# A change to a kernel

A Trainium2 kernel in raw Bass. Each change is traced through the code before it is run; then its result is given, and at the end why.

## The inputs

The reference program's inputs, by name, type and shape:

~~~text
L0_attn_hidden_states: float32 [1, 2048, 128]
L0_attn_Wi: float32 [128, 128]
L0_attn_Wg: float32 [128, 128]
L0_attn_Wo: float32 [128, 128]
L0_attn_A_diag: float32 [128]
L0_attn_B_param: float32 [128, 128, 2]
L0_attn_C_param: float32 [128, 128, 2]
L0_attn_D: float32 [128]
L0_attn_dt: float32 [128]
L0_attn_norm_weight: float32 [128]
L0_ffn_Wg: float32 [128, 128]
L0_ffn_bg: float32 [128]
L0_ffn_We: float32 [8, 128, 128]
L0_ffn_be: float32 [8, 128]
L1_attn_W_qkv: float32 [128, 384]
L1_attn_b_qkv: float32 [384]
L1_attn_W_o: float32 [128, 128]
L1_attn_b_o: float32 [128]
L1_ffn_Wqkv: float32 [6, 128, 3072]
L1_ffn_q_scale: float32 [6, 64]
L1_ffn_k_scale: float32 [6, 64]
L1_ffn_Wo: float32 [6, 1024, 128]
L1_ffn_ln_g: float32 [6, 128]
L1_ffn_ln_b: float32 [6, 128]
L1_ffn_W1: float32 [6, 128, 682]
L1_ffn_b1: float32 [6, 682]
L1_ffn_W2: float32 [6, 341, 128]
L1_ffn_b2: float32 [6, 128]
~~~

## The kernel

This version passes the check below. Parts that the changes do not touch are left out, as marked.

~~~python
import concourse.bass as bass
import concourse.mybir as mybir
from contextlib import ExitStack
fp32, bf16, u32 = mybir.dt.float32, mybir.dt.bfloat16, mybir.dt.uint32
ACT = mybir.ActivationFunctionType
ALU = mybir.AluOpType
AX = mybir.AxisListType
P = 128
T = 2048
TILES = T // P
BT = 512
BLOCKS = T // BT
DEPTH = 6
HEADS, DH = 16, 64
INNER = HEADS * DH
GROUPS = 4
GW = 4 * DH
WINDOW = 32
PREV = WINDOW
QC = 64
KC = QC + PREV
# ... lines 22 to 26 left out
KPROD = 8 * len(PRODUCTS)
CONSTS = (("ident", P), ("ones32", P), ("ones_mean", P), ("mask", 2 * 4 * KC), ("causal", 2 * P), ("iota8", 8),
# ... lines 29 to 35 left out
def normalise_and_transpose(nc, r, sem, k, to, to_first):
    with nc.Block() as block:
        @block.vector
        def _(dve):
# ... lines 40 to 47 left out
            for t in range(TILES):
                dve.tensor_scalar(r.x_norm[:, t, :], r.x[:, t, :], r.moments[:, t, 0:1], r.rstd[:, t:t + 1],
                                  ALU.subtract, ALU.mult).then_inc(sem.x_normed, 1)
        @block.scalar
        def _(act):
            act.wait_ge(sem.aggregated, (k + 1) * TILES)
            act.activation(r.std[:, :], r.moments[:, :, 1], ACT.Sqrt, bias=r.eps[:, 0:1]).then_inc(sem.std_ready, 1)
            for q in range(TILES // 4):
                act.wait_ge(sem.x_transposed, k * 4 + q + 1)
                act.copy(to[:, to_first + q * BT:to_first + (q + 1) * BT], r.banks[q][:, :]).then_inc(sem.x_copied, 1)
        @block.tensor
        def _(pe):
            for t in range(TILES):
                pe.wait_ge(sem.x_normed, k * TILES + t + 1)
                mm = pe.transpose(r.banks[t // 4][:, (t % 4) * P:(t % 4 + 1) * P], r.x_norm[:, t, :], r.ident[:, :])
                if t % 4 == 3:
                    mm.then_inc(sem.x_transposed, 1)
def oscillators(nc, r, sem):
# ... lines 66 to 68 left out
    with nc.Block() as block:
# ... lines 70 to 79 left out
        def _(pool):
            pool.wait_ge(sem.coefs_ready, 6)
            k = 0
            for s in range(r.N_POW - 1):
                m = r.powers[:, s, :]
                nxt = r.powers[:, s + 1, :]
                pool.tensor_tensor(r.pw_tmp[:, 0:1], m[:, 2:3], m[:, 3:4], ALU.mult).then_inc(sem.powered, 1)
                pool.tensor_tensor(r.pw_tmp[:, 1:2], m[:, 0:1], m[:, 1:2], ALU.add).then_inc(sem.powered, 1)
                pool.tensor_tensor(r.pw_tmp[:, 2:4], m[:, 0:2], m[:, 0:2], ALU.mult).then_inc(sem.powered, 1)
# ... lines 89 to 91 left out
                pool.tensor_scalar(nxt[:, 2:4], m[:, 2:4], r.pw_tmp[:, 1:2], None, ALU.mult).then_inc(sem.powered, 1)
# ... lines 93 to 95 left out
        def _(pe):
            pe.wait_ge(sem.wA_loaded, 80)
            for i in range(3):
                mm = pe.transpose(banks[4][:, i * P:(i + 1) * P], r.wA[:, i, :], r.ident[:, :])
            mm.then_inc(sem.wA_turned, 1)
            pe.wait_ge(sem.bc_split, 4)
            for i in range(4):
                mm = pe.transpose(banks[5][:, i * P:(i + 1) * P], r.bc[:, i, :], r.ident[:, :])
            mm.then_inc(sem.wA_turned, 1)
# ... lines 105 to 172 left out
        def _(dve):
# ... lines 174 to 183 left out
            link(dve.tensor_scalar(ct[:, 2:3], ca[:, 0:1], 0.0, co[:, 2:3], ALU.max, ALU.mult))
            link(dve.tensor_scalar(ct[:, 3:4], ct[:, 2:3], co[:, 2:3], 1.0, ALU.mult, ALU.add))
            link(dve.reciprocal(co[:, 0:1], ct[:, 3:4]))
            dve.tensor_scalar(co[:, 3:4], co[:, 0:1], co[:, 2:3], None, ALU.mult).then_inc(sem.coefs_ready, 1)
            dve.tensor_scalar(co[:, 1:2], ct[:, 2:3], co[:, 0:1], -1.0, ALU.mult, ALU.mult).then_inc(sem.coefs_ready, 1)
            dve.tensor_copy(r.powers[:, 0, 0:1], co[:, 0:1]).then_inc(sem.coefs_ready, 1)
            dve.tensor_copy(r.powers[:, 0, 1:2], co[:, 0:1]).then_inc(sem.coefs_ready, 1)
            dve.tensor_scalar(r.powers[:, 0, 2:3], ct[:, 2:3], co[:, 0:1], -1.0, ALU.mult, ALU.mult).then_inc(sem.coefs_ready, 1)
            dve.tensor_scalar(r.powers[:, 0, 3:4], co[:, 0:1], co[:, 2:3], None, ALU.mult).then_inc(sem.coefs_ready, 1)
            dve.tensor_scalar(r.diag_d[:, :], r.ident[:, :], ca[:, 2:3], None, ALU.mult).then_inc(sem.diag_ready, 1)
# ... lines 194 to 202 left out
            def run(z, y, counter, keep):
                with dve.Fori(0, ST // 4) as j4:
                    for i in range(4):
# ... lines 206 to 209 left out
                        dve.scalar_tensor_tensor(r.drive[:, :, :], y_old, co[:, 1:2], now, ALU.mult, ALU.add).then_inc(counter, 1)
                        dve.wait_ge(counter, done + 1)
                        dve.scalar_tensor_tensor(z, z, co[:, 0:1], r.drive[:, :, :], ALU.mult, ALU.add).then_inc(counter, 1)
                        dve.wait_ge(counter, done + 2)
                        dve.scalar_tensor_tensor(y, z, co[:, 2:3], y_old, ALU.mult, ALU.add).then_inc(counter, 1)
# ... lines 215 to 223 left out
            for s in range(r.LOG_CH):
# ... lines 225 to 229 left out
                dve.scalar_tensor_tensor(dst[:, 0, :, d:CH], zs, g[:, 0:1], src[:, 0, :, d:CH], ALU.mult, ALU.add).then_inc(sem.doubled, 1)
                dve.scalar_tensor_tensor(dst[:, 1, :, d:CH], zs, g[:, 3:4], src[:, 1, :, d:CH], ALU.mult, ALU.add).then_inc(sem.doubled, 1)
                k2 += 3
                dve.wait_ge(sem.doubled, k2)
                dve.scalar_tensor_tensor(dst[:, 0, :, d:CH], ysrc, g[:, 2:3], dst[:, 0, :, d:CH], ALU.mult, ALU.add).then_inc(sem.doubled, 1)
                dve.scalar_tensor_tensor(dst[:, 1, :, d:CH], ysrc, g[:, 1:2], dst[:, 1, :, d:CH], ALU.mult, ALU.add).then_inc(sem.doubled, 1)
# ... lines 236 to 244 left out
            for t in range(TILES + 2):
                if t < TILES:
# ... lines 247 to 249 left out
                    dve.tensor_tensor(r.silu[:, :], banks[t % 4][:, P:2 * P], r.sig[:, t % 2, :], ALU.mult).then_inc(sem.silu_ready, 1)
                    dve.wait_ge(sem.silu_ready, t + 1)
                    dve.tensor_tensor(r.gated[:, t % 2, :], banks[t % 4][:, 0:P], r.silu[:, :], ALU.mult).then_inc(sem.o_gated, 1)
# ... lines 253 to 256 left out
    with nc.Block() as block:
# ... lines 258 to 261 left out
        def _(dve):
# ... lines 263 to 265 left out
            for t in range(TILES):
                dve.scalar_tensor_tensor(r.x[:, t, :], r.a_out[:, t, :], r.rstd[:, t:t + 1], r.x[:, t, :], ALU.mult, ALU.add)
def experts(nc, r, sem):
    hT, banks = r.hT, r.banks
    with nc.Block() as block:
# ... lines 271 to 277 left out
        def _(pe):
            pe.wait_ge(sem.wB_loaded, 64)
            for t in range(TILES):
# ... lines 281 to 288 left out
                for h in range(2):
                    bank = banks[2 + 2 * (t % 2) + h]
                    pe.matmul(bank[:, :], hT[:, tok], r.wexp[:, 4 * h:4 * h + 4, :].rearrange("p e f -> p (e f)"), start=True, stop=False)
                    mm = pe.matmul(bank[:, :], r.ones_row[0:1, :], r.row_be[0:1, h * BT:(h + 1) * BT], start=False, stop=True)
                mm.then_inc(sem.experts_made, 1)
        @block.vector
        def _(dve):
            for t in range(TILES + 1):
                if t < TILES:
# ... lines 298 to 303 left out
                    dve.tensor_scalar(r.top_neg[:, p, :], r.top8[:, p, 0:1], -1.0, None, ALU.mult).then_inc(sem.top_neg, 1)
# ... lines 305 to 315 left out
                    dve.tensor_scalar(r.select[:, p, :], r.iota8[:, :], r.expert_f[:, p, :], r.top_p[:, p, :], ALU.is_equal, ALU.mult
# ... lines 317 to 342 left out
def causal_projections(nc, r, sem):
    hT, banks = r.hT, r.banks
    with nc.Block() as block:
# ... lines 346 to 360 left out
        def _(pe):
# ... lines 362 to 366 left out
            for t in range(TILES):
# ... lines 368 to 371 left out
                mm = pe.matmul(bank[:, (t % 4) * P:(t % 4 + 1) * P], r.ones_row[0:1, :], r.row_bv[0:1, :], start=False, stop=True)
                if t % 4 == 3:
                    mm.then_inc(sem.vC_made, 1)
        @block.vector
        def _(dve):
            dve.wait_ge(sem.wC_loaded, 96)
            for s in range(2):
                for b in range(BLOCKS):
                    dve.wait_ge(sem.qkC_made, s * BLOCKS + b + 1)
                    dve.tensor_scalar(r.qkf[:, s, b * BT:(b + 1) * BT], banks[4 * s + b][:, :], r.cols_bqk[:, s:s + 1],
                                      8 ** -0.5 if s == 0 else 1.0, ALU.add, ALU.mult).then_inc(sem.qkC_read, 1)
# ... lines 383 to 412 left out
def causal_attention(nc, r, sem):
# ... lines 414 to 421 left out
    def at(n, per_group, k):
        return n * per_group + (k + PRIMED)
    def first_query(b, kt):
        return max(0, kt - 4 * b) * P
    with nc.Block() as block:
        @block.sync
        def _(sp):
            def load(m):
                heads = bass.ds(m * NH, NH)
                for s, to in ((0, r.q_next), (1, r.k_next)):
                    sp.dma_start(to[0:KPROD, :, :], r.d_stack[s, heads].rearrange("h i d t -> (i d) h t")).then_inc(sem.stack_loaded, 16)
# ... lines 433 to 444 left out
        def _(pe):
            def maxima(m, i):
# ... lines 447 to 454 left out
                mm = pe.matmul(bank[:, 0:keys], r.q_next[0:KPROD, a, qt * P:(qt + 1) * P], r.k_next[0:KPROD, a, kb * BT:kb * BT + keys],
                               start=True, stop=not diag, skip_group_check=True)
                if diag:
                    mm = pe.matmul(bank[:, keys - P:keys], r.ident_bf[:, :], r.causal_bf[:, 0, :], start=False, stop=True, skip_group_check=True)
                mm.then_inc(sem.max_scored, 1)
# ... lines 460 to 464 left out
            def weights(n, i):
# ... lines 466 to 471 left out
                for h in range(2):
# ... lines 473 to 475 left out
                    mm = pe.matmul(bank[:, q0:BT], r.k_now[0:KPROD + 3, a, kt * P:(kt + 1) * P], r.q_now[0:KPROD + 3, a, b * BT + q0:(b + 1) * BT],
                                   start=True, stop=not diag, skip_group_check=True)
                    if diag:
                        mm = pe.matmul(bank[:, q0:q0 + P], r.ident_bf[:, :], r.causal_bf[:, 1, :], start=False, stop=True, skip_group_check=True)
                mm.then_inc(sem.weights_scored, 1)
            def values(n, i):
# ... lines 482 to 486 left out
                for h in range(2):
                    a = 2 * pair + h
                    mm = pe.matmul(acc[32 * a:32 * a + 32, q0:BT], r.v_now[:, kt, a, :], r.weights[:, i % 2, h, q0:BT],
                                   start=kt == 0, stop=kt == 4 * b + 3, skip_group_check=True)
                mm.then_inc(sem.valued, 1)
            def turn_outputs(n, b):
                pe.wait_ge(sem.acc_copied, at(n, BLOCKS, b + 1))
                pe.wait_ge(sem.outputs_taken, at(n, BLOCKS, b))
                for j in range(4):
                    mm = pe.transpose(misc[:, j * P:(j + 1) * P], r.acc_sb[:, j * P:(j + 1) * P], r.ident[:, :])
                mm.then_inc(sem.outputs_turned, 1)
# ... lines 498 to 539 left out
        def _(dve):
# ... lines 541 to 545 left out
            def finish_maxima(m):
# ... lines 547 to 550 left out
                dve.tensor_scalar(r.neg_max_c[:, 0:NH * TILES], r.max_c[:, :], -1.0, None, ALU.mult).then_inc(sem.max_ready_c, 1)
# ... lines 552 to 573 left out
            def take_outputs(n, b):
# ... lines 575 to 578 left out
                for j in range(4):
                    o = dve.tensor_tensor(r.attn_tok[:, 4 * b + j, bass.ds(n * 4 * 8, 32)].rearrange("p (a d) -> p a d", d=8),
                                          v[:, j, :, 0:8], r.inv_den[:, j, :].unsqueeze(2).to_broadcast([P, NH, 8]), ALU.mult)
# ... lines 582 to 622 left out
                    pe.matmul(banks[2 + u % 2][:, 0:P], r.aC_T[:, u % 2, :], r.woC[:, :], start=True, stop=False)
                    pe.matmul(banks[2 + u % 2][:, 0:P], r.ones_row[0:1, :], r.row_bo[0:1, :], start=False, stop=True).then_inc(sem.c_out, 1)
        @block.scalar
        def _(act):
            for t in range(TILES):
                act.wait_ge(sem.aC_turned, t + 1)
                if t >= 2:
                    act.wait_ge(sem.c_out, t - 1)
                act.copy(r.aC_T[:, t % 2, :], banks[t % 2][:, 0:P]).then_inc(sem.aC_copied, 1)
        @block.vector
        def _(dve):
            for t in range(TILES):
                dve.wait_ge(sem.c_out, t + 1)
                dve.tensor_tensor(r.x[:, t, :], r.x[:, t, :], banks[2 + t % 2][:, 0:P], ALU.add).then_inc(sem.c_added, 1)
def windowed_attention(nc, L, r, sem):
    ys, raw_q, raw_k, squares = r.ys, r.raw_q, r.raw_k, r.squares
    work, scores, pt_ps, out_ps = r.work_ps, r.scores_ps, r.pt_ps, r.out_ps
    def at(n, per_block, b, k):
        return n * (BLOCKS * per_block) + (b * per_block + k + PRIMED)
    PLACED = 16 * 12
    def exists(c, last):
        return c < BLOCKS or not last
    def run(engine, heads):
        first_blocks, _ = heads(L * GROUPS, 0, False)
        first_blocks()
        with engine.Fori(0, GROUPS - 1) as g:
            _, step = heads(L * GROUPS + g, g, False)
            for b in range(BLOCKS):
                step(b)
        _, step = heads(L * GROUPS + (GROUPS - 1), GROUPS - 1, True)
        for b in range(BLOCKS):
            step(b)
# ... lines 655 to 668 stand in the diff
        def _(sp):
            base = r.d_tab.rearrange("p (a n) -> p a n", a=4)
            for twice in range(2):
                sp.dma_start(r.tab_q[:, 2 * twice:2 * twice + 2, :], base[:, 0:2, PREV:]).then_inc(sem.tables_loaded, 16)
                sp.dma_start(r.tab_k[:, 2 * twice:2 * twice + 2, :], base[:, 2:4, :]).then_inc(sem.tables_loaded, 16)
            lay = bass.ds(L, 1)
            sp.dma_start(r.wo[:, :, :], r.d_wo[lay].rearrange("l (c p) n -> p (l c) n", p=P)).then_inc(sem.ffn_loaded, 16)
            sp.dma_start(r.w1[:, :], r.d_w1[lay].rearrange("l p n -> p (l n)")).then_inc(sem.ffn_loaded, 16)
            sp.dma_start(r.w2[:, 0:2, :], r.d_w2[lay, 0:2 * P].rearrange("l (c p) n -> p (l c) n", p=P)).then_inc(sem.ffn_loaded, 16)
            sp.dma_start(r.w2[0:INNER2 - 2 * P, 2, :], r.d_w2[lay, 2 * P:INNER2].rearrange("l p n -> p (l n)")).then_inc(sem.ffn_loaded, 16)
            def load_weights(n, g):
                sp.wait_ge(sem.weights_copied, n * 3 + PRIMED)
                for s in range(3):
                    sp.dma_start(r.w_stage[:, s, :],
                                 r.d_wqkv[lay, :, bass.ds(g * GW + s * INNER, GW)].rearrange("l p n -> p (l n)")
                                 ).then_inc(sem.weights_loaded, 16)
            load_weights(L * GROUPS, 0)
            place_heads(sp, L * GROUPS, 0)
            with sp.Fori(0, GROUPS - 1) as g:
                n = L * GROUPS + g
                load_weights(n + 1, g + 1)
                for b in range(BLOCKS):
                    place_heads(sp, n, b + 1)
            for b in range(BLOCKS - 1):
                place_heads(sp, L * GROUPS + (GROUPS - 1), b + 1)
        @block.tensor
        def _(pe):
            def heads(n, g, last):
                def project(c):
                    tokens = slice(PREV + c % BLOCKS * BT, PREV + (c % BLOCKS + 1) * BT)
                    if c % BLOCKS == 0:
                        pe.wait_ge(sem.weights_copied, (n + c // BLOCKS) * 3 + (2 + PRIMED))
                    for u in range(4):
                        if u < 2:
                            pe.wait_ge(sem.norm_read, at(n, 2, c, 0))
                        else:
# ... lines 705 to 726 stand in the diff
                            pe.wait_ge(sem.qk_read, at(n, 4, b, s + 3))
                        else:
                            pe.wait_ge(sem.v_read, at(n, 4, b - 1, s + 3))
                        pe.wait_ge(sem.squares_summed, at(n, 2, b, s + 1))
                        pe.matmul(work[s][:, :], r.ones32[:, :], squares[:, 2 * s, :], start=True, stop=True
                                  ).then_inc(sem.norm_made, 1)
                def score(b):
                    pe.wait_ge(sem.placed, at(n, PLACED, b, PLACED))
                    for u in range(4):
                        hp, jh = u // 2, u % 2
                        bank = scores[u]
                        pe.matmul(bank[:, 0:4 * KC], r.ident_bf[:, :], r.mask_bf[:, 0 if b == 0 and jh == 0 else 1, :],
                                  start=True, stop=False, skip_group_check=True)
                        for jj in range(2):
                            for odd in range(2):
                                c = 4 * jh + 2 * jj + odd
                                mm = pe.matmul(bank[64 * odd:64 * odd + 64, jj * 2 * KC:(jj + 1) * 2 * KC],
                                               r.q_pair[:, hp, c * QC:(c + 1) * QC],
                                               r.k_pair[:, hp, :, c * QC:c * QC + KC],
                                               start=False, stop=True, skip_group_check=True)
                        mm.then_inc(sem.scored, 1)
                def turn(b, a):
                    pe.wait_ge(sem.normalised, at(n, 4, b, a + 1))
                    if b or a:
                        pe.wait_ge(sem.turned_copied, at(n, 4, b, a))
                    else:
                        pe.wait_ge(sem.turned_copied, at(n, 4, 0, 0))
                    for j in range(4):
                        mm = pe.transpose(pt_ps[0:KC, j * P:(j + 1) * P], r.probs[:, a, j * KC:(j + 1) * KC], r.ident[:, :])
                    mm.then_inc(sem.turned, 1)
                def attend(b, a):
                    pe.wait_ge(sem.turned_copied, at(n, 4, b, a + 1))
                    if a % 2 == 0:
                        pe.wait_ge(sem.out_copied, at(n, 2, b, a // 2))
                    hp, jh = a // 2, a % 2
                    for jj in range(2):
                        for odd in range(2):
                            c = 4 * jh + 2 * jj + odd
                            for hh in range(2):
                                first = (2 * jj + hh) * P + odd * QC
                                head = 2 * hp + hh
                                mm = pe.matmul(out_ps[64 * hh:64 * hh + 64, c * QC:(c + 1) * QC],
                                               r.v_win[0:KC, b % 2, c, head * DH:(head + 1) * DH],
                                               r.turned_sb[0:KC, a % 2, first:first + QC],
                                               start=True, stop=True)
                    mm.then_inc(sem.attended, 1)
                def first_blocks():
# ... lines 774 to 794 stand in the diff
        def _(act):
            act.preload_act_table_set("natural_log_exp_and_others")
            def heads(n, g, last):
                def copy_raw(b, u):
                    if u == 0:
                        act.wait_ge(sem.multiplied, at(n, 8, b, 0))
                        act.wait_ge(sem.tail_copied, at(n, 1, b, 0))
                    act.wait_ge(sem.qk_made, at(n, 4, b, u + 1))
                    to = raw_q[:, u, :] if u < 2 else raw_k[:, u - 2, PREV:]
                    act.copy(to, work[u % 2][:, :]).then_inc(sem.qk_read, 1)
                def square(b, u):
                    act.wait_ge(sem.qk_read, at(n, 4, b, u + 1))
                    src = raw_q[:, u, :] if u < 2 else raw_k[:, u - 2, PREV:]
                    act.activation(squares[:, u, :], src, ACT.Square).then_inc(sem.squared, 1)
                def copy_v(b, v):
                    act.wait_ge(sem.v_made, at(n, 4, b, v + 1))
                    act.copy(r.v_win[0:KC, b % 2, 2 * v:2 * v + 2, :].rearrange("p c n -> p (c n)"),
                             work[v % 2][0:KC, :]).then_inc(sem.v_read, 1)
                def inverse_norms(b):
                    act.wait_ge(sem.rotated, at(n, 4, b, 0))
                    act.wait_ge(sem.norm_tail_copied, at(n, 1, b, 0))
                    to = (r.inv_q[:, :], r.inv_k[:, PREV:])
                    for s in range(2):
                        act.wait_ge(sem.norm_made, at(n, 2, b, s + 1))
                        act.activation(to[s], work[s][:, :], ACT.Ln, bias=r.tiny[:, 0:1],
                                       scale=float(2 ** 20)).then_inc(sem.norm_read, 1)
                    for s in range(2):
                        act.wait_ge(sem.norm_read, at(n, 2, b, s + 1))
                        act.activation(to[s], to[s], ACT.Exp, bias=r.half_shift[:, 0:1], scale=-0.5
                                       ).then_inc(sem.inverted_norms, 1)
                def exponentials(b, a):
                    act.wait_ge(sem.neg_max_ready, at(n, 4, b, a + 1))
                    for j in range(4):
                        e = act.activation(r.probs[:, a, j * KC:(j + 1) * KC], scores[a][:, j * KC:(j + 1) * KC], ACT.Exp,
                                           bias=r.neg_max[:, a, j:j + 1], scale=QK_SCALE,
                                           accum_out=r.sums[:, a, j:j + 1])
                    e.then_inc(sem.exponentiated, 1)
                def copy_out(b, pair):
                    act.wait_ge(sem.attended, at(n, 4, b, 2 * pair + 2))
                    act.copy(r.attn[:, bass.ds(g * 2 + pair, 1), b * BT:(b + 1) * BT].rearrange("p c n -> p (c n)"),
                             out_ps[:, :]).then_inc(sem.out_copied, 1)
                def first_blocks():
                    for u in range(4):
                        copy_raw(0, u)
                    for u in range(4):
                        square(0, u)
                    inverse_norms(0)
                    for u in range(4):
                        copy_raw(1, u)
                    for v in range(4):
                        copy_v(0, v)
                    for u in range(4):
                        square(1, u)
                    inverse_norms(1)
                def step(b):
                    for a in range(4):
                        exponentials(b, a)
                        if exists(b + 2, last):
                            copy_raw(b + 2, a)
                    if exists(b + 2, last):
# ... lines 855 to 863 stand in the diff
                return first_blocks, step
            run(act, heads)
        @block.vector
        def _(dve):
            dve.memset(raw_k[:, :, 0:PREV], 0.0).then_inc(sem.tables_ready, 1)
            dve.memset(r.inv_k[:, 0:PREV], 0.0).then_inc(sem.tables_ready, 1)
            dve.memset(r.k_pair[:, :, :, :], 0.0).then_inc(sem.tables_ready, 1)
            lay = bass.ds(L, 1)
            dve.wait_ge(sem.tables_loaded, L * 64 + 64)
            for s, col in enumerate((0, 1, 1, 0)):
                dve.tensor_scalar(r.tab_q[:, s, :], r.tab_q[:, s, :], r.qk_scale[:, lay, col], None, ALU.mult
                                  ).then_inc(sem.tables_ready, 1)
                dve.tensor_scalar(r.tab_k[:, s, :], r.tab_k[:, s, :], r.qk_scale[:, lay, 2 + col], None, ALU.mult
                                  ).then_inc(sem.tables_ready, 1)
            dve.wait_ge(sem.tables_ready, L * 11 + 11)
            def heads(n, g, last):
                def take_weights(m):
                    dve.wait_ge(sem.weights_loaded, m * 48 + 48)
                    dve.wait_ge(sem.qk_read, at(m, 4, 0, 0))
                    for s in range(2):
                        dve.tensor_copy(r.w_qk[:, 2 * s:2 * s + 2, :].rearrange("p h (a d) -> p h a d", a=4),
                                        r.w_stage[:, s, :].rearrange("p (a h d) -> p h a d", a=4, h=2)
                                        ).then_inc(sem.weights_copied, 1)
                def take_v_weights(m):
                    dve.wait_ge(sem.v_read, at(m, 4, 0, 0))
                    dve.tensor_copy(r.w_v[:, :], r.w_stage[:, 2, :]).then_inc(sem.weights_copied, 1)
                def multiply(b, steps):
                    for step in steps:
                        s, plane = step % 4, (0, 1, 1, 0)[step % 4]
                        if step == 0:
                            dve.wait_ge(sem.summed, at(n, 4, b, 0))
                            dve.wait_ge(sem.rotated, at(n, 4, b, 0))
                        if step < 4:
                            dve.wait_ge(sem.qk_read, at(n, 4, b, plane + 1))
                            dve.tensor_tensor(r.prod_q[:, s, :], raw_q[:, plane, :], r.tab_q[:, s, :], ALU.mult
                                              ).then_inc(sem.multiplied, 1)
                        else:
                            if step == 4:
                                dve.wait_ge(sem.tail_copied, at(n, 1, b, 0))
                            dve.wait_ge(sem.qk_read, at(n, 4, b, plane + 3))
                            dve.tensor_tensor(r.prod_k[:, s, :], raw_k[:, plane, :], r.tab_k[:, s, :], ALU.mult
                                              ).then_inc(sem.multiplied, 1)
                def finish_rotation(b, half):
                    if half == 0:
# ... lines 908 to 921 stand in the diff
                                      AX.X, ALU.max).then_inc(sem.max_ready, 1)
                    dve.wait_ge(sem.max_ready, at(n, 4, b, a + 1))
                    dve.tensor_scalar(r.neg_max[:, a, :], r.row_max[:, a, :], -QK_SCALE, None, ALU.mult
                                      ).then_inc(sem.neg_max_ready, 1)
                def invert_sums(b, a):
                    dve.wait_ge(sem.exponentiated, at(n, 4, b, a + 1))
                    dve.reciprocal(r.inv_sums[:, a, :], r.sums[:, a, :]).then_inc(sem.sums_inverted, 1)
                def copy_turned(b, a):
                    dve.wait_ge(sem.turned, at(n, 4, b, a + 1))
                    if a >= 2:
                        dve.wait_ge(sem.attended, at(n, 4, b, a - 1))
                    else:
                        dve.wait_ge(sem.attended, at(n, 4, b, 0))
                    dve.tensor_copy(r.turned_sb[0:KC, a % 2, :], pt_ps[0:KC, :]).then_inc(sem.turned_copied, 1)
                def first_blocks():
                    take_weights(n)
                    take_v_weights(n)
                    multiply(0, range(8))
                    for half in range(4):
# ... lines 941 to 959 stand in the diff
                        take_v_weights(n + 1)
                return first_blocks, step
            run(dve, heads)
        @block.gpsimd
        def _(pool):
            def heads(n, g, last):
                def sum_products(b):
                    for x, prod in enumerate((r.prod_q, r.prod_k)):
                        for half, op in ((0, ALU.subtract), (1, ALU.add)):
                            pool.wait_ge(sem.multiplied, at(n, 8, b, 4 * x + 2 * half + 2))
                            pool.tensor_tensor(prod[:, 2 * half, :], prod[:, 2 * half, :], prod[:, 2 * half + 1, :], op
                                               ).then_inc(sem.summed, 1)
                def sum_squares(b):
                    for s in range(2):
                        pool.wait_ge(sem.squared, at(n, 4, b, 2 * s + 2))
                        pool.tensor_tensor(squares[:, 2 * s, :], squares[:, 2 * s, :], squares[:, 2 * s + 1, :], ALU.add
                                           ).then_inc(sem.squares_summed, 1)
                def copy_tail(b):
                    pool.wait_ge(sem.multiplied, at(n, 8, b, 8))
                    pool.wait_ge(sem.qk_read, at(n, 4, b, 4))
                    tail = raw_k[:, :, BT:BT + PREV]
                    pool.tensor_tensor(raw_k[:, :, 0:PREV], tail, r.zeros[:, :, :], ALU.add).then_inc(sem.tail_copied, 1)
                def copy_norm_tail(b):
                    pool.wait_ge(sem.inverted_norms, at(n, 2, b, 2))
                    pool.wait_ge(sem.rotated, at(n, 4, b, 4))
                    tail = r.inv_k[:, BT:BT + PREV]
                    pool.tensor_tensor(r.inv_k[:, 0:PREV], tail, r.zeros[:, 0, :], ALU.add).then_inc(sem.norm_tail_copied, 1)
                def normalise(b, a):
                    pool.wait_ge(sem.sums_inverted, at(n, 4, b, a + 1))
                    probs = r.probs[:, a, :].rearrange("p (j k) -> p j k", j=4)
                    pool.tensor_tensor(probs, probs, r.inv_sums[:, a, :].unsqueeze(2).to_broadcast([P, 4, KC]), ALU.mult
                                       ).then_inc(sem.normalised, 1)
# ... lines 992 to 999 left out
                def step(b):
                    for a in range(4):
                        normalise(b, a)
                    if exists(b + 1, last):
                        copy_norm_tail(b + 1)
                    if exists(b + 2, last):
# ... lines 1006 to 1010 left out
def output_and_ffn(nc, L, r, sem):
# ... lines 1012 to 1015 left out
    def at(per_block, b, k):
        return L * (BLOCKS * per_block) + (b * per_block + k + PRIMED)
    with nc.Block() as block:
# ... lines 1019 to 1027 left out
        def down(pe, b):
# ... lines 1029 to 1031 left out
            for m, (first, size) in enumerate(MID):
                mm = pe.matmul(banks[6][:, :], r.w2[0:size, m, :], r.inner[0:size, b % 2, m, :], start=m == 0, stop=m == 2)
            mm.then_inc(sem.ffn_made, 1)
        @block.tensor
        def _(pe):
            pe.wait_ge(sem.ffn_loaded, L * 64 + 64)
            for b in range(BLOCKS):
# ... lines 1039 to 1041 left out
                for c in range(8):
                    mm = pe.matmul(banks[b % 2][:, :], r.wo[:, c, :], r.attn[:, c, cols], start=c == 0, stop=c == 7)
                mm.then_inc(sem.projected_out, 1)
# ... lines 1045 to 1047 left out
            for b in range(BLOCKS):
# ... lines 1049 to 1053 left out
                for m, (first, size) in enumerate(MID):
                    for gate in (1, 0):
# ... lines 1056 to 1058 left out
                        elif b >= 1:
                            pe.wait_ge(sem.gate_applied, at(3, b, m - 2))
                        bank = banks[2 * m + gate]
                        pe.matmul(bank[0:size, :], r.w1[:, gate * INNER2 + first:gate * INNER2 + first + size],
# ... lines 1063 to 1072 left out
        def _(dve):
            for b in range(BLOCKS + 1):
# ... lines 1075 to 1087 left out
                if b >= 1:
                    c = b - 1
                    dve.wait_ge(sem.inverse_std, at(1, c, 1))
                    dve.tensor_tensor(r.scaled[:, c % 2, :], r.centred[:, c % 2, :], r.inv_std[:, :], ALU.mult).then_inc(sem.scaled, 1)
                    dve.wait_ge(sem.scaled, at(1, c, 1))
                    dve.tensor_scalar(r.normed[:, c, :], r.scaled[:, c % 2, :], r.ln_gb[:, lay, 0], r.ln_gb[:, lay, 1],
                                      ALU.mult, ALU.add).then_inc(sem.ffn_normed, 1)
            for b in range(BLOCKS):
                for m, (first, size) in enumerate(MID):
# ... lines 1097 to 1100 left out
                    dve.scalar_tensor_tensor(r.inner[0:size, b % 2, m, :], banks[2 * m][0:size, :], r.b1_now[0:size, m:m + 1],
                                             r.gate[0:size, m, :], ALU.add, ALU.mult).then_inc(sem.gate_applied, 1)
# ... lines 1103 to 1106 left out
            dve.tensor_copy(r.ys[0:64, PREV:], y[0:64, 1:]).then_inc(sem.attn_shifted, 1)
            dve.tensor_copy(r.ys[64:128, PREV:], y[64:128, 0:T]).then_inc(sem.attn_shifted, 1)
        @block.scalar
        def _(act):
# ... lines 1111 to 1123 left out
            for b in range(BLOCKS):
                for m, (first, size) in enumerate(MID):
# ... lines 1126 to 1132 left out
def semaphores(nc, ctx):
    sem = Record()
    sem.consts_loaded = ctx.enter_context(nc.semaphore("consts_loaded"))
    sem.x_loaded = ctx.enter_context(nc.semaphore("x_loaded"))
    sem.small_loaded = ctx.enter_context(nc.semaphore("small_loaded"))
    sem.cleared = ctx.enter_context(nc.semaphore("cleared"))
    sem.stats = ctx.enter_context(nc.semaphore("stats"))
    sem.aggregated = ctx.enter_context(nc.semaphore("aggregated"))
    sem.std_ready = ctx.enter_context(nc.semaphore("std_ready"))
    sem.rstd_ready = ctx.enter_context(nc.semaphore("rstd_ready"))
    sem.x_normed = ctx.enter_context(nc.semaphore("x_normed"))
    sem.x_transposed = ctx.enter_context(nc.semaphore("x_transposed"))
    sem.x_copied = ctx.enter_context(nc.semaphore("x_copied"))
    sem.wA_loaded = ctx.enter_context(nc.semaphore("wA_loaded"))
    sem.colsA_loaded = ctx.enter_context(nc.semaphore("colsA_loaded"))
    sem.powered = ctx.enter_context(nc.semaphore("powered"))
    sem.wA_turned = ctx.enter_context(nc.semaphore("wA_turned"))
    sem.bc_split = ctx.enter_context(nc.semaphore("bc_split"))
    sem.wA_ready = ctx.enter_context(nc.semaphore("wA_ready"))
    sem.xi_made = ctx.enter_context(nc.semaphore("xi_made"))
    sem.xi_copied = ctx.enter_context(nc.semaphore("xi_copied"))
    sem.bu_made = ctx.enter_context(nc.semaphore("bu_made"))
    sem.bu_copied = ctx.enter_context(nc.semaphore("bu_copied"))
    sem.diag_ready = ctx.enter_context(nc.semaphore("diag_ready"))
    sem.og_made = ctx.enter_context(nc.semaphore("og_made"))
    sem.o_gated = ctx.enter_context(nc.semaphore("o_gated"))
    sem.oT_copied = ctx.enter_context(nc.semaphore("oT_copied"))
    sem.aT_added = ctx.enter_context(nc.semaphore("aT_added"))
    sem.o_turned = ctx.enter_context(nc.semaphore("o_turned"))
    sem.aout_made = ctx.enter_context(nc.semaphore("aout_made"))
    sem.dt_exp = ctx.enter_context(nc.semaphore("dt_exp"))
    sem.sig_ready = ctx.enter_context(nc.semaphore("sig_ready"))
    sem.colchain = ctx.enter_context(nc.semaphore("colchain"))
    sem.coefs_ready = ctx.enter_context(nc.semaphore("coefs_ready"))
    sem.state_zeroed = ctx.enter_context(nc.semaphore("state_zeroed"))
    sem.osc1 = ctx.enter_context(nc.semaphore("osc1"))
    sem.osc2 = ctx.enter_context(nc.semaphore("osc2"))
    sem.osc_kept = ctx.enter_context(nc.semaphore("osc_kept"))
    sem.doubled = ctx.enter_context(nc.semaphore("doubled"))
    sem.silu_ready = ctx.enter_context(nc.semaphore("silu_ready"))
    sem.o_std = ctx.enter_context(nc.semaphore("o_std"))
    sem.o_rstd = ctx.enter_context(nc.semaphore("o_rstd"))
    sem.wB_loaded = ctx.enter_context(nc.semaphore("wB_loaded"))
    sem.router_exp = ctx.enter_context(nc.semaphore("router_exp"))
    sem.routed = ctx.enter_context(nc.semaphore("routed"))
    sem.experts_scaled = ctx.enter_context(nc.semaphore("experts_scaled"))
    sem.experts_made = ctx.enter_context(nc.semaphore("experts_made"))
    sem.top_found = ctx.enter_context(nc.semaphore("top_found"))
    sem.top_neg = ctx.enter_context(nc.semaphore("top_neg"))
    sem.index_found = ctx.enter_context(nc.semaphore("index_found"))
    sem.expert_found = ctx.enter_context(nc.semaphore("expert_found"))
    sem.expert_cast = ctx.enter_context(nc.semaphore("expert_cast"))
    sem.prob_ready = ctx.enter_context(nc.semaphore("prob_ready"))
    sem.selected = ctx.enter_context(nc.semaphore("selected"))
    sem.experts_summed = ctx.enter_context(nc.semaphore("experts_summed"))
    sem.moe_added = ctx.enter_context(nc.semaphore("moe_added"))
    sem.wC_loaded = ctx.enter_context(nc.semaphore("wC_loaded"))
    sem.parts_ready = ctx.enter_context(nc.semaphore("parts_ready"))
    sem.stacked = ctx.enter_context(nc.semaphore("stacked"))
    sem.qkC_made = ctx.enter_context(nc.semaphore("qkC_made"))
    sem.qkC_read = ctx.enter_context(nc.semaphore("qkC_read"))
    sem.vC_made = ctx.enter_context(nc.semaphore("vC_made"))
    sem.v_cleared = ctx.enter_context(nc.semaphore("v_cleared"))
    sem.vC_copied = ctx.enter_context(nc.semaphore("vC_copied"))
    sem.ones3_set = ctx.enter_context(nc.semaphore("ones3_set"))
    sem.ones_placed = ctx.enter_context(nc.semaphore("ones_placed"))
    sem.stack_loaded = ctx.enter_context(nc.semaphore("stack_loaded"))
    sem.max_split = ctx.enter_context(nc.semaphore("max_split"))
    sem.max_placed = ctx.enter_context(nc.semaphore("max_placed"))
    sem.taken = ctx.enter_context(nc.semaphore("taken"))
    sem.v_taken = ctx.enter_context(nc.semaphore("v_taken"))
    sem.part_max_done = ctx.enter_context(nc.semaphore("part_max_done"))
    sem.max_scored = ctx.enter_context(nc.semaphore("max_scored"))
    sem.max_ready_c = ctx.enter_context(nc.semaphore("max_ready_c"))
    sem.outputs_taken = ctx.enter_context(nc.semaphore("outputs_taken"))
    sem.max_turned = ctx.enter_context(nc.semaphore("max_turned"))
    sem.exp_done = ctx.enter_context(nc.semaphore("exp_done"))
    sem.weights_scored = ctx.enter_context(nc.semaphore("weights_scored"))
    sem.acc_copied = ctx.enter_context(nc.semaphore("acc_copied"))
    sem.valued = ctx.enter_context(nc.semaphore("valued"))
# ... lines 1213 to 1224 left out
    sem.rotated = ctx.enter_context(nc.semaphore("rotated"))
# ... lines 1226 to 1238 left out
    sem.summed = ctx.enter_context(nc.semaphore("summed"))
# ... lines 1240 to 1243 left out
    sem.qk_read = ctx.enter_context(nc.semaphore("qk_read"))
    sem.v_made = ctx.enter_context(nc.semaphore("v_made"))
    sem.v_read = ctx.enter_context(nc.semaphore("v_read"))
    sem.norm_made = ctx.enter_context(nc.semaphore("norm_made"))
    sem.norm_read = ctx.enter_context(nc.semaphore("norm_read"))
# ... lines 1249 to 1275 left out
def looped(sem):
    return (sem.qk_made, sem.qk_read, sem.v_made, sem.v_read, sem.norm_made, sem.norm_read, sem.norm_tail_copied,
# ... lines 1278 to 1283 left out
            sem.rotated, sem.scaled, sem.scored, sem.squared, sem.stack_loaded, sem.summed, sem.sums_inverted,
            sem.tail_copied, sem.taken, sem.turned, sem.turned_copied, sem.v_taken, sem.value_made, sem.valued,
            sem.variance_made, sem.weights_copied, sem.weights_scored)
def program(nc, ins, const, out):
    ctx = ExitStack()
    with ctx:
# ... lines 1290 to 1302 left out
        r.mask_bf = sb("mask_bf", [P, 2, 4 * KC], bf16)
# ... lines 1304 to 1314 left out
        first = {}
        k = 0
        for name, cols in CONSTS:
            first[name] = k
            k += cols
        with ExitStack() as own:
            mask_f = sb("mask_f", [P, 2, 4 * KC], within=own)
            causal_f = sb("causal_f", [P, 2, P], within=own)
            with nc.Block() as block:
                @block.sync
                def _(sp):
                    sp.dma_start(r.x[:, :, :], ins['L0_attn_hidden_states'].rearrange("o (t p) c -> p (o t) c", p=P)).then_inc(sem.x_loaded, 16)
                    for name, to in (("ident", r.ident[:, :]), ("ones32", r.ones32[:, :]), ("ones_mean", r.ones_mean[:, :]),
# ... lines 1328 to 1330 left out
                        sp.dma_start(to, const[:, first[name]:first[name] + n]).then_inc(sem.consts_loaded, 16)
# ... lines 1332 to 1429 left out
        r.d_tab = const[:, first["base_tab"]:]
        r.y = sb("y", [P, 1 + T])
        with ExitStack() as d:
            r.ys = sb("ys", [P, PREV + T], within=d)
# ... lines 1434 to 1447 left out
            with nc.Block() as block:
# ... lines 1449 to 1468 left out
                def _(dve):
                    dve.memset(r.b1[:, :, :], 0.0).then_inc(sem.b1_cleared, 1)
                    dve.memset(r.y[:, 0:1], 0.0).then_inc(sem.cleared, 1)
                    dve.memset(r.ys[:, 0:PREV], 0.0)
                    dve.memset(r.zeros[:, :, :], 0.0)
                    dve.wait_ge(sem.cleared, 1)
                    dve.tensor_copy(r.ys[0:64, PREV:], r.y[0:64, 1:]).then_inc(sem.y_shifted, 1)
                    dve.tensor_copy(r.ys[64:128, PREV:], r.y[64:128, 0:T]).then_inc(sem.y_shifted, 1)
            layers(nc, r, sem, sb)
        with ExitStack() as own:
            out_sb = sb("out_sb", [P, TILES, P], within=own)
            with nc.Block() as block:
                @block.tensor
                def _(pe):
                    for t in range(TILES):
                        mm = pe.transpose(r.banks[t // 4][:, (t % 4) * P:(t % 4 + 1) * P], r.y[:, 1 + t * P:1 + (t + 1) * P], r.ident[:, :])
                        if t % 4 == 3:
                            mm.then_inc(sem.y_turned, 1)
# ... lines 1487 to 1494 left out
                def _(sp):
                    to = out.rearrange("o (t p) c -> p (o t) c", p=P)
                    for q in range(4):
                        sp.wait_ge(sem.out_summed, q + 1)
                        sp.dma_start(to[:, 4 * q:4 * q + 4, :], out_sb[:, 4 * q:4 * q + 4, :]).then_inc(sem.out_stored, 16)
                    sp.wait_ge(sem.out_stored, 64)
LN_2_10 = 6.931471805599453
def layers(nc, r, sem, sb):
# ... lines 1503 to 1505 left out
    with nc.Fori(0, DEPTH) as L:
        with ExitStack() as a:
            r.w_stage = sb("w_stage", [P, 3, GW], within=a)
            r.w_qk = sb("w_qk", [P, 4, P], within=a)
            r.w_v = sb("w_v", [P, GW], within=a)
# ... lines 1511 to 1515 left out
            r.inv_q = sb("inv_q", [P, BT], within=a)
            r.inv_k = sb("inv_k", [P, BT + PREV], within=a)
            r.prod_q = sb("prod_q", [P, 4, BT], within=a)
            r.prod_k = sb("prod_k", [P, 4, BT + PREV], within=a)
            r.rot_q = sb("rot_q", [P, 2, BT], within=a)
            r.rot_k = sb("rot_k", [P, 2, BT + PREV], within=a)
            r.q_pair = sb("q_pair", [P, 2, BT], within=a)
            r.k_pair = sb("k_pair", [P, 2, 2, BT + PREV], within=a)
            r.v_win = sb("v_win", [P, 2, 8, GW], within=a)
            r.probs = sb("probs", [P, 4, 4 * KC], within=a)
# ... lines 1526 to 1542 left out
def constants():
# ... lines 1544 to 1548 left out
    q = np.arange(P)[:, None] % QC
    key = np.arange(KC)[None, :] - PREV
# ... lines 1551 to 1553 left out
    first = later.copy()
    for head in range(2):
        first[:QC, head * KC:head * KC + PREV] = -1e30
    c["mask"] = np.concatenate([first, later], 1)
# ... lines 1558 to 1560 left out
    half = np.arange(0, DH, 2, dtype=np.float64)[:, None]
    pos = np.arange(-PREV, BT, dtype=np.float64)[None, :]
    angle = pos / 10000.0 ** (half / DH)
    scale = ((half + 0.4 * DH) / (1.4 * DH)) ** ((pos - BT // 2) / (WINDOW // 2))
# ... lines 1565 to 1583 left out
~~~

## The check

Each version is built for the chip and then run in the instruction-level simulator with its race detector on. The run must end, and the outputs must be finite and agree with the reference within bounds. A version can fail by a data race, a semaphore race, a deadlock, NaN or inf, wrong values, a read of memory that it has not written, or a refusal by the build. The simulator fills memory that was never written with NaN and refuses most reads of bytes that still belong to an earlier tile.

## Change 1, to the kernel above

~~~diff
--- before.py
+++ after.py
@@ -655,14 +655,14 @@
     def place_heads(sp, n, b):
         for half in range(2):
             sp.wait_ge(sem.rotated, at(n, 4, b, half + 1))
-            for hp in range(2):
-                sp.dma_start(r.q_pair[64 * half:64 * half + 64, hp, :], r.rot_q[64 * hp:64 * hp + 64, half, :]
+            for a in range(4):
+                to = 64 * half + 32 * (a % 2)
+                sp.dma_start(r.k_pair[to:to + 32, a // 2, a % 2, :], r.rot_k[32 * a:32 * a + 32, half, :]
                              ).then_inc(sem.placed, 16)
         for half in range(2):
             sp.wait_ge(sem.rotated, at(n, 4, b, half + 3))
-            for a in range(4):
-                to = 64 * half + 32 * (a % 2)
-                sp.dma_start(r.k_pair[to:to + 32, a // 2, a % 2, :], r.rot_k[32 * a:32 * a + 32, half, :]
+            for hp in range(2):
+                sp.dma_start(r.q_pair[64 * half:64 * half + 64, hp, :], r.rot_q[64 * hp:64 * hp + 64, half, :]
                              ).then_inc(sem.placed, 16)
     with nc.Block() as block:
         @block.sync
@@ -705,22 +705,21 @@
                             pe.wait_ge(sem.qk_read, at(n, 4, c, u - 1))
                         pe.matmul(work[u % 2][:, :], r.w_qk[:, u, :], ys[:, tokens],
                                   start=True, stop=True).then_inc(sem.qk_made, 1)
-                def project_v(c):
-                    if c % BLOCKS == 0:
+                def project_v(c, v):
+                    if c % BLOCKS == 0 and v == 0:
                         pe.wait_ge(sem.weights_copied, (n + c // BLOCKS) * 3 + (3 + PRIMED))
-                    for v in range(4):
-                        if v >= 2:
-                            pe.wait_ge(sem.v_read, at(n, 4, c, v - 1))
-                        elif last and c == BLOCKS - 1:
-                            pe.wait_ge(sem.norm_read, at(n, 2, c, 2))
-                        else:
-                            pe.wait_ge(sem.qk_read, at(n, 4, c + 1, v + 3))
-                        for half in range(2):
-                            chunk = 2 * v + half
-                            first = c % BLOCKS * BT + chunk * QC
-                            mm = pe.matmul(work[v % 2][0:KC, half * GW:(half + 1) * GW], ys[:, first:first + KC], r.w_v[:, :],
-                                           start=True, stop=True)
-                        mm.then_inc(sem.v_made, 1)
+                    if v >= 2:
+                        pe.wait_ge(sem.v_read, at(n, 4, c, v - 1))
+                    elif last and c == BLOCKS - 1:
+                        pe.wait_ge(sem.norm_read, at(n, 2, c, 2))
+                    else:
+                        pe.wait_ge(sem.qk_read, at(n, 4, c + 1, v + 3))
+                    for half in range(2):
+                        chunk = 2 * v + half
+                        first = c % BLOCKS * BT + chunk * QC
+                        mm = pe.matmul(work[v % 2][0:KC, half * GW:(half + 1) * GW], ys[:, first:first + KC], r.w_v[:, :],
+                                       start=True, stop=True)
+                    mm.then_inc(sem.v_made, 1)
                 def norms(b):
                     for s in range(2):
                         if b == 0:
@@ -774,21 +773,22 @@
                     project(0)
                     norms(0)
                     project(1)
-                    project_v(0)
+                    for v in range(4):
+                        project_v(0, v)
                     norms(1)
                 def step(b):
                     score(b)
                     if exists(b + 2, last):
                         project(b + 2)
-                    if exists(b + 1, last):
-                        project_v(b + 1)
                     turn(b, 0)
-                    for a in range(1, 4):
-                        turn(b, a)
-                        attend(b, a - 1)
-                    if exists(b + 2, last):
-                        norms(b + 2)
-                    attend(b, 3)
+                    for a in range(4):
+                        if exists(b + 1, last):
+                            project_v(b + 1, a)
+                        if a < 3:
+                            turn(b, a + 1)
+                        elif exists(b + 2, last):
+                            norms(b + 2)
+                        attend(b, a)
                 return first_blocks, step
             run(pe, heads)
         @block.scalar
@@ -855,9 +855,11 @@
                         for u in range(4):
                             square(b + 2, u)
                     if exists(b + 1, last):
-                        for v in range(4):
+                        for v in range(3):
                             copy_v(b + 1, v)
                     copy_out(b, 0)
+                    if exists(b + 1, last):
+                        copy_v(b + 1, 3)
                     if exists(b + 2, last):
                         inverse_norms(b + 2)
                     copy_out(b, 1)
@@ -908,14 +910,10 @@
                         dve.wait_ge(sem.placed, at(n, PLACED, b, 0))
                         dve.wait_ge(sem.inverted_norms, at(n, 2, b, 2))
                         dve.wait_ge(sem.norm_tail_copied, at(n, 1, b, 0))
-                    if half < 2:
-                        dve.wait_ge(sem.summed, at(n, 4, b, half + 1))
-                        dve.scalar_tensor_tensor(r.rot_q[:, half, :], r.inv_q[:, :], 1e12,
-                                                 r.prod_q[:, 2 * half, :], ALU.min, ALU.mult).then_inc(sem.rotated, 1)
-                    else:
-                        dve.wait_ge(sem.summed, at(n, 4, b, half + 1))
-                        dve.scalar_tensor_tensor(r.rot_k[:, half - 2, :], r.inv_k[:, :], 1e12,
-                                                 r.prod_k[:, 2 * (half - 2), :], ALU.min, ALU.mult).then_inc(sem.rotated, 1)
+                        dve.wait_ge(sem.summed, at(n, 4, b, 4))
+                    to, inv, prod = (r.rot_k, r.inv_k, r.prod_k) if half < 2 else (r.rot_q, r.inv_q, r.prod_q)
+                    dve.scalar_tensor_tensor(to[:, half % 2, :], inv[:, :], 1e12, prod[:, 2 * (half % 2), :],
+                                             ALU.min, ALU.mult).then_inc(sem.rotated, 1)
                 def maximum(b, a):
                     dve.wait_ge(sem.scored, at(n, 4, b, a + 1))
                     dve.tensor_reduce(r.row_max[:, a, :], scores[a][:, 0:4 * KC].rearrange("p (j k) -> p j k", j=4),
@@ -941,19 +939,21 @@
                         finish_rotation(0, half)
                     multiply(1, range(8))
                 def step(b):
+                    maximum(b, 0)
+                    maximum(b, 1)
+                    maximum(b, 2)
+                    invert_sums(b, 0)
+                    maximum(b, 3)
                     for a in range(4):
-                        maximum(b, a)
-                        if a >= 2:
-                            invert_sums(b, a - 2)
-                    for half in range(4):
                         if exists(b + 1, last):
-                            finish_rotation(b + 1, half)
-                        if half < 2:
-                            invert_sums(b, half + 2)
-                    for a in range(4):
+                            finish_rotation(b + 1, a)
+                        if a < 3:
+                            invert_sums(b, a + 1)
+                        if a == 3 and exists(b + 2, last):
+                            multiply(b + 2, range(0, 2))
                         copy_turned(b, a)
-                        if exists(b + 2, last):
-                            multiply(b + 2, range(2 * a, 2 * a + 2))
+                    if exists(b + 2, last):
+                        multiply(b + 2, range(2, 8))
                     if not last and b == 1:
                         take_weights(n + 1)
                     if not last and b == 2:
~~~

### Trace

1. Hunks in order.
- `place_heads`: the eight `rot_k`→`k_pair` DMAs now follow `rotated` 1 and 2, and the four `rot_q`→`q_pair` DMAs follow 3 and 4; `placed`.
- `project_v(c, v)`: one v per call; banks `work[0..1]`, `v_made`, `v_read`, `w_v`.
- PE `first_blocks` and `step`: `project_v` is spread between `turn` and `attend`; `norms` sits before `attend(b, 3)`.
- ACT `step`: `copy_v(b+1, 3)` moves behind `copy_out(b, 0)`; `v_win`, `out_ps`.
- `finish_rotation`: k in halves 0 and 1, q in 2 and 3; one wait for `summed` 4.
- DVE `step`: maxima, inversions, rotations, turned copies and products in a new order.

2. Does the placing match the rotation? `to, inv, prod = (r.rot_k, r.inv_k, r.prod_k) if half < 2 else (r.rot_q, r.inv_q, r.prod_q)` makes `rotated` 1, 2 the two k halves and 3, 4 the q halves. The DMAs wait `half + 1` for k and `half + 3` for q, so each reads a half already written. The count is 2·4 + 2·2 = 12 DMAs of 16, which is `PLACED = 16 * 12`. Partition slices, planes and operand widths (544 for k, 512 for q) keep their pairing. `score` waits for the full 192, so no partial DMA count is relied on.

3. Could the rotation read `prod_k` before it is summed? `dve.wait_ge(sem.summed, at(n, 4, b, 4))` at half 0 needs all four Pool increments: q subtract, q add, k subtract, k add. That covers halves 1 to 3 too. `sum_products` waits only for `multiplied`, and DVE has issued all eight products of that block earlier, in `first_blocks` or at the end of the previous step. The stronger wait adds no cycle.

4. Overwrites around the rotation. `rot_k` and `rot_q` are guarded at half 0 by `placed, at(n, PLACED, b, 0)`, the complete previous placing. `k_pair` is now rewritten first: could `score(b)` still be reading it? The DMAs of b+1 need `rotated` of b+1, which DVE makes after `maximum(b, 3)`, and that waits `scored, at(n, 4, b, 4)`. All scores are finished. `copy_norm_tail` waits `rotated` 4 and `inverse_norms` waits `rotated` of the whole prior block, so `inv_k` and `inv_q` survive until read.

5. The `work` banks, for step 0 of a group that is not last. `project(2)` uses work 0,1,0,1; then `project_v(1, v)` uses 0,1,0,1; then `norms(2)` uses 0,1. v=0 waits `qk_read` (2, 3) and v=1 waits (2, 4), the ACT reads of u=2 and u=3. v=2 and v=3 wait `v_read` (1, 1) and (1, 2). `norms(2)` waits `v_read` (1, 3) and (1, 4). The next `project` waits `norm_read`. Each bank is read before it is rewritten, so no PE/ACT bank collision of the kind the Trainium skill's PSUM page describes arises here. The weight wait, now under `v == 0`, still precedes all four uses in PE order.

6. Last group. Step 2 has no `project(4)` and no `norms(4)`; `project_v(3, 0)` and `(3, 1)` take `norm_read, at(n, 2, 3, 2)`, raised in ACT's step 1. Step 3 has no `project_v(4)`. The branches leave `turn` 0..3 and `attend` 0..3 whole: a=0,1,2 give turns 1,2,3, and attends run 0..3.

7. Deadlock in a middle step b. DVE runs max 0, 1, 2, then `invert_sums(b, 0)`, which needs ACT exp 0, which needs max 0 only. max 3 follows. ACT's `copy_raw(b+2, 0..3)` need `project(b+2)`, issued right after `score(b)`; PE's u=2 needs `qk_read` 1, after exp 0. exp 1 and exp 2 have their maxima before DVE blocks, so nothing closes there. ACT then goes through exp 3, raw 3 and squares to `copy_v`.
PE: turn 0 needs normalised 1, from inversion 0. `project_v(b+1, 0)` needs raw 2. turn 1 needs inversion 1 and turned copy 0; DVE does rotation 0, inversion 1, copy 0. Attend 0 follows.
`project_v` 1; turn 2 needs inversion 2 and copy 1, both next on DVE; attend 1. `project_v` 2 needs `v_read` 1, and ACT's `copy_v` 0 needs only v_made 1.

8. The second half is the tight part. DVE does inversion 3 before copy 2; copy 2 needs turn 2 and attend 0, both done. Turn 3 needs normalised 4 and copy 2. Attend 2 waits `out_copied, at(n, 2, b, 1)`: ACT's `copy_out(b, 0)` stands behind `copy_v(b+1, 2)`, whose matmul PE issued before attend 2, and needs attend 1. It closes.
If ACT still had `copy_v(b+1, 3)` first, it would wait for PE's v=3, which now lies after attend 2: a cycle. The move in the ACT hunk removes exactly that.
PE's v=3 then needs `v_read` 2. `norms(b+2)` needs `v_read` 4, from ACT after `copy_out(b, 0)`, and `squares_summed`.

9. Can `squares_summed` hang on DVE? Lines 1006 to 1010 are left out, so Pool may sum products first. That would need `multiplied` up to 8 for b+2, whose last six products follow `copy_turned(b, 3)`. That copy needs turn 3 and attend 1, both before `norms` on PE. The products need `qk_read` of b+2, already issued, and `tail_copied` of b+1 from an earlier step. `copy_norm_tail(b+1)` needs `rotated` 4, before those products. Either order progresses. `inverse_norms(b+2)` precedes `copy_out(b, 1)`, but `norms` precedes `attend(b, 3)` on PE, so that pair closes too.

10. `prod_q` overwritten early? `multiply(b+2, range(0, 2))` is at a=3, after `finish_rotation(b+1, 3)`, and step 0 waits `rotated` and `summed` for the whole of b+1. Steps 2 to 7 inherit that wait on the same queue.

11. Turned copies and statistics. `turned_sb` keeps its waits on `attended`; `pt_ps` keeps `turned_copied`. `sums`, `neg_max` and `probs` of b+1 wait on DVE maxima issued after copy 3 of step b, hence after every `turned`.

12. `v_win`: does the moved `copy_v(b+1, 3)` race? Slot (b+1) % 2 was last read by `attend(b-1)`, and ACT already waited `attended` 4 in `copy_out(b-1, 1)`. For the read, `norms(b+1)` on PE waited `v_read` (b, 4) before `attend(b, 0)`. In the last group `attend(3, 0)` has no such norms; it waits both `out_copied` of block 2, and `copy_out(2, 1)` comes after `copy_v(3, 3)` on ACT. The Trainium skill's TensorE page calls ACT strict FIFO, though not in terms of completion; the exponentials of block 3, on ACT later still, feed `turned_copied` too. This is the least explicit order.

13. Weights. `take_weights(n+1)` at step 1 waits `qk_read` of blocks 0..3, reached in that step. `take_v_weights(n+1)` at step 2 waits `v_read` of block 3, whose last copy needs `copy_out(2, 0)` and not DVE's later work. PE uses the new `w_v` only in step 3. No cycle.

14. Weighing: every rewritten slot has a closing wait, the counts match and the interleaving advances. The riskiest new access is `copy_v(b+1, 3)`, between the two output copies; `norms`' wait for `v_read` (b+1, 4) closes it, save in the last group, where ACT order and `out_copied` do. A pass is the forecast.

Verdict before the run: it passes the check (chance of passing: 91 in 100).

### Result

The version passed the check.

## Why change 1 passed

A near version deadlocked:

~~~text
DeadlockException: Deadlock detected!
simulate(): machine quiescent with 41 timeline(s) still parked — deadlock:
  core 0 I-6886: parked on SemWait { wait: SyncWait { sync_type: semaphore, id: 190, ant_name: Some("rotated"), wait_mode: sem_ge_reg, wait_value: None, wait_reg: Some("SP_tmp_6883") }, receive_overhead_ns: 0 }
  core 0 I-7239: parked on SemWait { wait: SyncWait { sync_type: semaphore, id: 195, ant_name: Some("out_copied"), wait_mode: sem_ge_reg, wait_value: None, wait_reg: Some("PE_tmp_7236") }, receive_overhead_ns: 29 }
[cut]
~~~

From that version to this one:

~~~diff
--- before.py
+++ after.py
@@ -856,7 +856,9 @@
                             square(b + 2, u)
                     if exists(b + 1, last):
-                        for v in range(4):
+                        for v in range(3):
                             copy_v(b + 1, v)
                     copy_out(b, 0)
+                    if exists(b + 1, last):
+                        copy_v(b + 1, 3)
                     if exists(b + 2, last):
                         inverse_norms(b + 2)
~~~

The place that could most easily have broken is the meeting of PE and ACT in a step. On PE, `project_v(b + 1, a)` and `attend(b, a)` now alternate, so the fourth value product is issued behind `attend(b, 2)`. That attend has `a % 2 == 0` and waits `out_copied` for `at(n, 2, b, 1)`, which `copy_out(b, 0)` on ACT raises.

With `for v in range(4)` ahead of `copy_out(b, 0)`, ACT would wait in `copy_v(b + 1, 3)` for the fourth `v_made`. PE would not issue that product before `attend(b, 2)` got its `out_copied`. Each engine would wait for the other.

The near version is exactly that: its message shows I-7239 parked on `out_copied` with a `PE_tmp` register. The `rotated` wait in an `SP_tmp` register likely is `place_heads` starved downstream. The list is cut, so ACT's own wait on `v_made` is not shown, but the only differing lines fix it.

In the passing version `for v in range(3)` needs only products issued before `attend(b, 2)`, and `copy_out(b, 0)` needs only attends 0 and 1. `copy_v(b + 1, 3)` follows. The deciding rule comes from the code: each engine meets its waits in program order, so two queues must not each stand at a wait whose signal the other holds behind the wait at which it stands itself.

The trace in hindsight. The forecast was right. Step 8 decided it: it followed `attend(b, 2)` to `copy_out(b, 0)` and named the cycle that an unmoved `copy_v(b+1, 3)` makes, which is the near version's deadlock.

Step 9 argues around left-out Pool lines by taking both orders. Step 12 leaves the last group's `v_win` read on ACT order. It already names the second path: `attend(3, 0)` waits `turned_copied`, which goes back through `exponentials(3, 0)`, issued after `copy_v(3, 3)` on ACT; that path too rests on ACT order. The pass settles the open doubts for the simulator only; a chip run is not run.

To carry over. When work on one engine is moved behind a wait, list the other engine's instructions that consume it and check that none stands ahead of the signal which that wait needs.
